# First layer norm's normalising step moved from the Vector engine to the Scalar engine, with a GpSimd-made per-row shift

A Trainium2 kernel in raw Bass, reviewed for correctness before it was run.

## The reference

~~~python
import numpy as np
import jax
import jax.numpy as jnp
def _softmax(x, axis=-1):
    return jax.nn.softmax(x, axis=axis)
def _gelu(x):
    return jax.nn.gelu(x, approximate=True)
def _silu(x):
    return jax.nn.silu(x)
def _sigmoid(x):
    return jax.nn.sigmoid(x)
def _layernorm(x, axis=-1, eps=1e-05):
    m = jnp.mean(x, axis=axis, keepdims=True)
    v = jnp.var(x, axis=axis, keepdims=True)
    return (x - m) / jnp.sqrt(v + eps)
def _scatter_add(tgt, idx, src, axis=0):
    return tgt.at[idx].add(src)
def _segment_sum(src, seg, n):
    return jax.ops.segment_sum(src, seg, n)
kernel_name = 'mk_seq_preln_d1_jaxref_r8_ceba30'
def setup_inputs(seed: int=0):
    np.random.seed(seed)
    _w = jnp.asarray
    def _L0_attn_setup():
        import jax, jax.numpy as jnp
        import numpy as np
        H = 16
        EPS_DEN = 1e-06
        def _decay_scan(x, decay, init):
            xT = jnp.moveaxis(x, 2, 0)
            def step(s, xt):
                s = decay * s + xt
                return (s, s)
            _, ys = jax.lax.scan(step, init, xT)
            return jnp.moveaxis(ys, 0, 2)
        def _phi(z):
            return jax.nn.elu(z) + 1.0
        def _reference_tuple_inner(x, w_qkv, w_out, decay_param):
            B, T, Hid = x.shape
            D = Hid // H
            qkv = x @ w_qkv
            q, k, v = jnp.split(qkv, 3, axis=-1)
            def to_bhtd(t):
                return t.reshape(B, T, H, D).transpose(0, 2, 1, 3)
            q = _phi(to_bhtd(q))
            k = _phi(to_bhtd(k))
            v = to_bhtd(v)
            decay = jax.nn.sigmoid(decay_param).reshape(1, H, 1)
            init = jnp.zeros((B, H, D), dtype=x.dtype)
            running_kv = _decay_scan(k * v, decay, init)
            running_ksum = _decay_scan(k, decay, init)
            den = jnp.clip(jnp.sum(q * running_ksum, axis=-1, keepdims=True), EPS_DEN, None)
            out = q * running_kv / den
            out = out.transpose(0, 2, 1, 3).reshape(B, T, Hid) @ w_out
            new_kv = running_kv[:, :, -1, :]
            new_ksum = running_ksum[:, :, -1, :]
            return (out, new_kv, new_ksum)
        key = jax.random.key(seed)
        k1, k2, k3 = jax.random.split(key, 3)
        x = jax.random.normal(k1, (2, 512, 256), dtype=jnp.float32)
        w_qkv = jax.random.normal(k2, (256, 768), dtype=jnp.float32) * 0.02
        w_out = jax.random.normal(k3, (256, 256), dtype=jnp.float32) * 0.02
        decay_param = jnp.full((H,), 0.95, dtype=jnp.float32)
        return {'x': x, 'w_qkv': w_qkv, 'w_out': w_out, 'decay_param': decay_param}
    _L0_attn_in = _L0_attn_setup()
    def _L0_ffn_setup():
        import jax, jax.numpy as jnp
        import numpy as np
        B, S, H = (1, 64, 256)
        I = 192
        E = 32
        K = 4
        SCALE = 1.8
        key = jax.random.key(seed)
        ks = jax.random.split(key, 9)
        init = lambda k, shape: jax.random.normal(k, shape, jnp.float32) * (1.0 / np.sqrt(shape[-1]))
        return {'x': jax.random.normal(ks[0], (B, S, H), jnp.float32), 'router_w': init(ks[1], (E, H)), 'router_b': jnp.zeros((E,), jnp.float32), 'gate_w': init(ks[2], (E, I, H)), 'up_w': init(ks[3], (E, I, H)), 'down_w': init(ks[4], (E, H, I)), 'shared_gate_w': init(ks[5], (I, H)), 'shared_up_w': init(ks[6], (I, H)), 'shared_down_w': init(ks[7], (H, I))}
    _L0_ffn_in = _L0_ffn_setup()
    _d = {'L0_attn_x': _L0_attn_in['x'], 'L0_attn_w_qkv': _L0_attn_in['w_qkv'], 'L0_attn_w_out': _L0_attn_in['w_out'], 'L0_attn_decay_param': _L0_attn_in['decay_param'], 'L0_ffn_router_w': _L0_ffn_in['router_w'], 'L0_ffn_router_b': _L0_ffn_in['router_b'], 'L0_ffn_gate_w': _L0_ffn_in['gate_w'], 'L0_ffn_up_w': _L0_ffn_in['up_w'], 'L0_ffn_down_w': _L0_ffn_in['down_w'], 'L0_ffn_shared_gate_w': _L0_ffn_in['shared_gate_w'], 'L0_ffn_shared_up_w': _L0_ffn_in['shared_up_w'], 'L0_ffn_shared_down_w': _L0_ffn_in['shared_down_w']}
    _x0 = _d['L0_attn_x']
    _d['L0_attn_x'] = jax.random.normal(jax.random.fold_in(jax.random.key(seed), 1), (8, 512, 256), dtype=_x0.dtype)
    del _x0
    return _d
def reference(L0_attn_x, L0_attn_w_qkv, L0_attn_w_out, L0_attn_decay_param, L0_ffn_router_w, L0_ffn_router_b, L0_ffn_gate_w, L0_ffn_up_w, L0_ffn_down_w, L0_ffn_shared_gate_w, L0_ffn_shared_up_w, L0_ffn_shared_down_w):
    def _L0_attn_ref(x, w_qkv, w_out, decay_param):
        import jax, jax.numpy as jnp
        import numpy as np
        H = 16
        EPS_DEN = 1e-06
        def _decay_scan(x, decay, init):
            xT = jnp.moveaxis(x, 2, 0)
            def step(s, xt):
                s = decay * s + xt
                return (s, s)
            _, ys = jax.lax.scan(step, init, xT)
            return jnp.moveaxis(ys, 0, 2)
        def _phi(z):
            return jax.nn.elu(z) + 1.0
        def _reference_tuple_inner(x, w_qkv, w_out, decay_param):
            B, T, Hid = x.shape
            D = Hid // H
            qkv = x @ w_qkv
            q, k, v = jnp.split(qkv, 3, axis=-1)
            def to_bhtd(t):
                return t.reshape(B, T, H, D).transpose(0, 2, 1, 3)
            q = _phi(to_bhtd(q))
            k = _phi(to_bhtd(k))
            v = to_bhtd(v)
            decay = jax.nn.sigmoid(decay_param).reshape(1, H, 1)
            init = jnp.zeros((B, H, D), dtype=x.dtype)
            running_kv = _decay_scan(k * v, decay, init)
            running_ksum = _decay_scan(k, decay, init)
            den = jnp.clip(jnp.sum(q * running_ksum, axis=-1, keepdims=True), EPS_DEN, None)
            out = q * running_kv / den
            out = out.transpose(0, 2, 1, 3).reshape(B, T, Hid) @ w_out
            new_kv = running_kv[:, :, -1, :]
            new_ksum = running_ksum[:, :, -1, :]
            return (out, new_kv, new_ksum)
        return _reference_tuple_inner(x, w_qkv, w_out, decay_param)[0]
    def _L0_ffn_ref(x, router_w, router_b, gate_w, up_w, down_w, shared_gate_w, shared_up_w, shared_down_w):
        import jax, jax.numpy as jnp
        import numpy as np
        B, S, H = (1, 64, 256)
        I = 192
        E = 32
        K = 4
        SCALE = 1.8
        b, s, h = x.shape
        xf = x.reshape(-1, h).astype(jnp.float32)
        logits = xf @ router_w.T + router_b
        top_vals, top_idx = jax.lax.top_k(logits, K)
        rw = jax.nn.softmax(top_vals, axis=-1) * SCALE
        combine = jnp.einsum('tke,tk->te', jax.nn.one_hot(top_idx, E, dtype=xf.dtype), rw)
        g = jax.nn.silu(jnp.einsum('th,eih->tei', xf, gate_w))
        u = jnp.einsum('th,eih->tei', xf, up_w)
        routed = jnp.einsum('tei,ehi,te->th', g * u, down_w, combine)
        sg = jax.nn.silu(xf @ shared_gate_w.T)
        su = xf @ shared_up_w.T
        shared = sg * su @ shared_down_w.T
        return (routed + shared).reshape(b, s, h)
    x = L0_attn_x
    x = x + _L0_attn_ref(_layernorm(x, axis=-1), L0_attn_w_qkv, L0_attn_w_out, L0_attn_decay_param)
    x = x + _L0_ffn_ref(_layernorm(x, axis=-1), L0_ffn_router_w, L0_ffn_router_b, L0_ffn_gate_w, L0_ffn_up_w, L0_ffn_down_w, L0_ffn_shared_gate_w, L0_ffn_shared_up_w, L0_ffn_shared_down_w)
    return x
_drawn_inputs = setup_inputs
def setup_inputs(seed=0):
    import zlib
    import numpy as np
    out = dict(_drawn_inputs(seed))
    spreads = {'L0_attn_decay_param': (0.949999988079071, 0.6), 'L0_ffn_router_b': (0.0, 0.1)}
    factors = {'L0_attn_w_qkv': 3.524, 'L0_attn_w_out': 3.43}
    for name, (base, spread) in spreads.items():
        noise = np.random.default_rng([zlib.crc32(name.encode()), seed]).standard_normal(out[name].shape)
        drawn = base * np.exp(spread * noise) if base else spread * noise
        out[name] = jnp.asarray(drawn.astype(out[name].dtype))
    for name, factor in factors.items():
        out[name] = (out[name] * factor).astype(out[name].dtype)
    return out
~~~

## The kernel before

This version passed the check below.

Parts that the change does not touch are left out, as marked.

~~~python
import concourse.bass as bass
from concourse import mybir
from contextlib import ExitStack
def moe_block(nc, x, w_qkv, w_out, decay_param, router_w, router_b, gate_w, up_w, down_w,
              shared_gate_w, shared_up_w, shared_down_w, out):
    f32, f16, i32, u32 = mybir.dt.float32, mybir.dt.float16, mybir.dt.int32, mybir.dt.uint32
    ALU = mybir.AluOpType
    ACT = mybir.ActivationFunctionType
    AX = mybir.AxisListType
    P = 128
    NB, S, H = x.shape
    T = NB * S
    NT = T // P
    TS = S // P
    HC = H // P
    HEADS = decay_param.shape[0]
    D = H // HEADS
    E, I, _ = gate_w.shape
    K = 4
    LN_EPS = 1e-5
    DEN_EPS = 1e-6
    IC = I - P
    GU = 2 * I
    GUW = HC * 2 * GU
    DNW = 4 * H
    EW = GUW + DNW
    NE = E + 1
    PREP = 3
    EARLY = PREP * NB
    ROUTED = T * K // P + E
    TILES = ROUTED + NT
    ROUND = 4
    SCALE = 1.8
    xv = x.rearrange("b (j p) h -> b p j h", p=P)
    ctx = ExitStack()
    with ctx:
        def sb(name, shape, dt):
            return ctx.enter_context(nc.sbuf_tensor(name, shape, dt))
        def ps(name, shape, dt=f32):
            return ctx.enter_context(nc.psum_tensor(name, shape, dt))
        def sem(name):
            return ctx.enter_context(nc.semaphore(name))
        xn2_dram = nc.dram_tensor("xn2_scratch", [T, 2 * H], f16, kind="Internal").ap()
        TERMS = K + 1
        y_dram = nc.dram_tensor("y_scratch", [T * TERMS + ROUTED * P, H], f32, kind="Internal").ap()
# ... lines 46 to 50 left out
        W = sb("W", [P, NE * EW], f16)
        LATE = (NE - EARLY) * EW // 2
        late = W[:, EARLY * EW:NE * EW].bitcast(f32)
        ARENA = 8960
# ... lines 55 to 63 left out
        carve = carver(late, LATE)
        xnT = carve(HC * S).rearrange("p (c t) -> p c t", c=HC)
        wqkv_sb = carve(HC * 3 * H).rearrange("p (c n) -> p c n", c=HC)
        wout_sb = carve(HC * H).rearrange("p (c n) -> p c n", c=HC)
        kv = [carve(S) for _ in range(HC)]
        kphi = [carve(S) for _ in range(HC)]
        qks = [carve(S) for _ in range(HC)]
        qphi = [carve(S) for _ in range(HC)]
        ksum = [carve(S) for _ in range(HC)]
        kvsum = [carve(S) for _ in range(HC)]
        attn_words = carve(HC * S)
        attnT = attn_words.rearrange("p (c t) -> p c t", c=HC)
        rden_rows = attn_words.rearrange("p (j h) -> p j h", j=TS)
        xn = carve(TS * H).rearrange("p (j h) -> p j h", j=TS)
        blockones_at = carve(P)
        rden = carve(TS * HEADS)
        carve = carver(arena, ARENA)
        gu_nat = carve(PREP * 3 * H).rearrange("p (e m h) -> p e m h", e=PREP, m=3)
        dn_nat = carve(PREP * HC * (I + IC)).rearrange("p (e c i) -> p e c i", e=PREP, c=HC)
        x_sb = [carve(TS * H).rearrange("p (j h) -> p j h", j=TS) for _ in range(2)]
        x1_sb = carve(TS * H).rearrange("p (j h) -> p j h", j=TS)
        xn2 = x1_sb
        xn2_split = carve(TS * H).bitcast(f16).rearrange("p (j s h) -> p j s h", j=TS, s=2)
        xT2 = [carve(H).bitcast(f16).rearrange("p (s c t) -> p s c t", s=2, c=HC) for _ in range(2)]
        STAGED = PREP * (3 * H + HC * (I + IC))
        carve = carver(arena[:, STAGED:], ARENA - STAGED)
        chosen = [carve(E * NT // 2).bitcast(f16) for _ in range(K)]
        dest = carve(E * NT)
        picked = carve(E * NT)
        wide = [carve(2 * H) for _ in range(2)]
        carve = carver(arena[:, STAGED:], K * E * NT // 2)
        lo_hot = [carve(K * P).rearrange("p (k s) -> p k s", k=K) for _ in range(2)]
        DVE_HOT = K - 1
# ... lines 97 to 172 left out
        consts_loaded = sem("consts_loaded")
        wattn_loaded = sem("wattn_loaded")
        x_loaded = [sem(f"x_loaded{n}") for n in range(2)]
        residual_loaded = sem("residual_loaded")
        wstage_loaded = sem("wstage_loaded")
        x1_stored = sem("x1_stored")
        xn2_stored = sem("xn2_stored")
        setup_pool = sem("setup_pool")
        consts_made = sem("consts_made")
        setup_mm = sem("setup_mm")
        setup_act = sem("setup_act")
        setup_dve = sem("setup_dve")
        ln_stats = [sem(f"ln_stats{n}") for n in range(2)]
        ln_aggr = [sem(f"ln_aggr{n}") for n in range(2)]
        ln_vare = [sem(f"ln_vare{n}") for n in range(2)]
        ln_rstd = [sem(f"ln_rstd{n}") for n in range(2)]
        xn_ready = sem("xn_ready")
        xn_transposed = sem("xn_transposed")
        xnT_ready = sem("xnT_ready")
        k_ready, q_ready, v_ready = sem("k_ready"), sem("q_ready"), sem("v_ready")
        k_acted, q_acted = sem("k_acted"), sem("q_acted")
        kphi_done, kv_done, ksum_done = sem("kphi_done"), sem("kv_done"), sem("ksum_done")
        qphi_done, kvsum_done = sem("qphi_done"), sem("kvsum_done")
        qks_done, qkv_done = sem("qks_done"), sem("qkv_done")
        den_ready = sem("den_ready")
        den_clipped, den_inverted = sem("den_clipped"), sem("den_inverted")
        rden_spread, rden_turned = sem("rden_spread"), sem("rden_turned")
        attn_done = sem("attn_done")
        proj_ready = sem("proj_ready")
        x1_done = sem("x1_done")
        xn2_ready = sem("xn2_ready")
# ... lines 204 to 238 left out
        R_ROUNDS, S_ROUNDS = ROUTED // ROUND, NT // ROUND
        ALL_ROUNDS = R_ROUNDS + S_ROUNDS
# ... lines 241 to 257 left out
        class Step:
            def __init__(self, b, parity, half, before=True, now=True, after=True):
                self.b, self.parity, self.half = b, parity, half
                self.before, self.now, self.after = before, now, after
# ... lines 262 to 271 left out
        SLOTS = [("prep", n) for n in range(3)] + [("xn", c) for c in range(HC)] + [("prep", n) for n in range(3, 6)] \
# ... lines 273 to 284 left out
        def wait_bank(eng, kind, n, st):
# ... lines 286 to 292 left out
            elif slot % 3 < HC:
                eng.wait_ge(*evacuated("xn", slot % 3, -1))
        def load_experts(eng, which):
            routed = PREP if which is not None else E % PREP
            if which is None:
                which = bass.ds(E - routed, routed)
            for src, dst in ((gate_w[which, 0:P], gu_nat[:, 0:routed, 0]), (gate_w[which, P:I], gu_nat[0:IC, 0:routed, 1]),
                             (up_w[which, 0:P - IC], gu_nat[IC:P, 0:routed, 1]), (up_w[which, P - IC:I], gu_nat[:, 0:routed, 2])):
                eng.dma_start(dst, src.rearrange("e p h -> p e h")).then_inc(wstage_loaded, 16)
            for q in range(routed):
                eng.dma_start(dn_nat[:, q, :, 0:I], down_w[which][q:q + 1].rearrange("e (c p) i -> p (e c) i", p=P)).then_inc(wstage_loaded, 16)
            if routed < PREP:
                for src, dst in ((shared_gate_w[0:P], gu_nat[:, routed, 0]), (shared_gate_w[P:I], gu_nat[0:IC, routed, 1]),
                                 (shared_up_w[0:P - IC], gu_nat[IC:P, routed, 1]), (shared_up_w[P - IC:I], gu_nat[:, routed, 2])):
                    eng.dma_start(dst, src).then_inc(wstage_loaded, 16)
                eng.dma_start(dn_nat[:, routed, :, 0:I], shared_down_w.rearrange("(c p) i -> p c i", p=P)).then_inc(wstage_loaded, 16)
        WSTAGE = 16 * (4 + PREP)
        LATE_STEPS = range(NB + 1, -(-NE // PREP))
        LAST_WSTAGE = WSTAGE * LATE_STEPS[-1] + WSTAGE + 16 * 4
        def staged(b):
            return LAST_WSTAGE if isinstance(b, int) and b == LATE_STEPS[-1] else WSTAGE * b + WSTAGE
        WS = 256.0
        @block.sync
        def _(sp):
            def sp_round(i, kind):
# ... lines 318 to 347 left out
                if isinstance(i, int) and i == ALL_ROUNDS:
                    for c in range(ROUND):
                        sp.wait_ge(out_stored[c], 16 * S_ROUNDS)
            sp.dma_start(x_sb[0], xv[0]).then_inc(x_loaded[0], 16)
            sp.dma_start(wqkv_sb, w_qkv.rearrange("(c p) n -> p c n", p=P)).then_inc(wattn_loaded, 16)
            sp.dma_start(x_sb[1], xv[1]).then_inc(x_loaded[1], 16)
            load_experts(sp, bass.ds(0, PREP))
            def step(st):
# ... lines 356 to 382 left out
        def _(pool):
# ... lines 384 to 386 left out
            nc.gpsimd.memset(mhalf[:, :], -0.5).then_inc(consts_made, 1)
            nc.gpsimd.memset(zero[:, :], 0.0).then_inc(consts_made, 1)
            nc.gpsimd.memset(eps[:, :], LN_EPS).then_inc(consts_made, 1)
            pool.wait_ge(setup_pool, 2)
            nc.gpsimd.affine_select(out=ident32[:, :], in_=ident32[:, :], compare_op=ALU.not_equal, fill=1.0,
                                    base=0, pattern=[[-1, P]], channel_multiplier=1).then_inc(consts_made, 1)
            hv = headsel.rearrange("p (h d) -> p h d", d=D)
            nc.gpsimd.affine_select(out=hv, in_=hv, compare_op=ALU.not_equal, fill=1.0,
                                    base=0, pattern=[[-1, HEADS], [0, D]], channel_multiplier=1).then_inc(consts_made, 1)
            pool.wait_ge(consts_made, 6)
            nc.gpsimd.tensor_copy(ident16[:, :], ident32[:, :]).then_inc(consts_made, 1)
            nc.gpsimd.iota(iota_i[:, :], [[1, ROUTED]], base=0, channel_multiplier=0).then_inc(setup_pool, 1)
# ... lines 399 to 402 left out
            nc.gpsimd.iota(gtab[:, 0:K * NT], [[P, K * NT]], base=P, channel_multiplier=1).then_inc(setup_pool, 1)
            pool.wait_ge(setup_pool, 6)
            nc.gpsimd.tensor_copy(iota_e[:, :], iota_i[:, 0:E]).then_inc(route_made, 1)
            nc.gpsimd.tensor_copy(iota_s[:, :], iota_i[:, :]).then_inc(route_made, 1)
# ... lines 407 to 412 left out
            def hold(semaphore, value):
                if not isinstance(value, int):
                    value = pool.to_reg(value)
                    pool.wait_ge(route_made, 9)
                pool.wait_ge(semaphore, value)
            def pool_round(i, kind):
                for c in range(ROUND):
# ... lines 420 to 425 left out
                        nc.gpsimd.indirect_dma_start(y_dram[:, :], bass.IndirectOffsetOnAxis(ap=scur[:, c:c + 1], axis=0), y_sb[c], None).then_inc(y_stored[c], 16)
                for c in range(ROUND):
                    t = ROUND * i + c
                    if kind_of(t - 1, i, kind) == "shared":
                        j, r = t - 1 - ROUTED, (c - 1) % ROUND
                        pool.wait_ge(terms_scaled, j + 1)
                        nc.gpsimd.tensor_tensor(terms[r][:, 1:3], terms[r][:, 1:3], terms[r][:, 3:5], ALU.add).then_inc(pairs_added, 1)
                        pool.wait_ge(pairs_added, j + 1)
                        nc.gpsimd.tensor_tensor(terms[r][:, 1], terms[r][:, 1], terms[r][:, 2], ALU.add).then_inc(terms_added, 1)
            def gather(c):
                nc.gpsimd.indirect_dma_start(xg[c], None, xn2_dram[:, :], bass.IndirectOffsetOnAxis(ap=gcur[:, c:c + 1], axis=0)).then_inc(xg_loaded[c], 16)
            def root(n, b):
                pool.wait_ge(ln_aggr[n], TS * b + TS)
                nc.gpsimd.tensor_tensor(vare[n][:, :], mv[n][:, :, 1], eps[:, :], ALU.add).then_inc(ln_vare[n], 1)
                pool.wait_ge(ln_vare[n], b + 1)
                nc.gpsimd.tensor_tensor(rstd[n][:, :], vare[n][:, :], mhalf[:, :], ALU.pow).then_inc(ln_rstd[n], 1)
            def double_tail(b):
                pool.wait_ge(wstage_loaded, staged(b))
                nc.gpsimd.tensor_tensor(dn_nat[:, :, :, I:I + IC], dn_nat[:, :, :, P:I],
                                        zero[:, :].unsqueeze(1).unsqueeze(1).to_broadcast([P, PREP, HC, IC]), ALU.add).then_inc(tail_doubled, 1)
            def k_sum_product(b, c):
                pool.wait_ge(qphi_done, HC * b + c + 1)
                pool.wait_ge(ksum_done, HC * b + c + 1)
                nc.gpsimd.tensor_tensor(qks[c], qphi[c], ksum[c], ALU.mult).then_inc(qks_done, 1)
            def kv_sum_product(b, c):
                pool.wait_ge(kvsum_done, HC * b + c + 1)
                nc.gpsimd.tensor_tensor(kvsum[c], qphi[c], kvsum[c], ALU.mult).then_inc(qkv_done, 1)
            def step(st):
                b = st.b
                if st.after:
                    root(0, b + 1)
                if st.now:
# ... lines 458 to 463 left out
                if st.before:
                    pool.wait_ge(hi_done, b)
                    nc.gpsimd.tensor_tensor(xn2_split[:, :, 1], xn2, xn2_split[:, :, 0], ALU.subtract).then_inc(split_done, 1)
                if st.now:
                    k_sum_product(b, 1)
# ... lines 469 to 471 left out
            for b in LATE_STEPS:
                double_tail(b)
                for n in range(9):
                    m = 9 * b + n
                    hi, lo, width = w_halves(PREP * b + n // 3, n % 3)
                    pool.wait_ge(prep_hi, m + 1)
                    nc.gpsimd.tensor_tensor(lo, wide[m % 2][:, 0:width], hi, ALU.subtract).then_inc(prep_lo, 1)
            pool.wait_ge(xn2_stored, 16 * NB)
            pool.wait_ge(prep_transposed, 9 * (LATE_STEPS[-1] + 1))
            hold(gcur_done, 1)
            for c in range(ROUND):
# ... lines 483 to 485 left out
        def _(act):
            act.dma_start(decay_in[:, :], decay_param.rearrange("(h o) -> h o", o=1)).then_inc(consts_loaded, 16)
            act.dma_start(rb_row[:, :], router_b.rearrange("(o e) -> o e", o=1)).then_inc(consts_loaded, 16)
            act.dma_start(rw_nat, router_w).then_inc(consts_loaded, 16)
            act.dma_start(wout_sb, w_out.rearrange("(c p) n -> p c n", p=P)).then_inc(wattn_loaded, 16)
            act.wait_ge(setup_mm, 1)
            nc.scalar.activation(decay[:, :], psK[:, 0:HC], ACT.Exp, scale=-1.0).then_inc(setup_act, 1)
            nc.scalar.activation(blockones, psQ[:, 0:P], ACT.Copy).then_inc(setup_act, 1)
            nc.scalar.activation(rb[:, :], psV[:, 0:E], ACT.Copy).then_inc(setup_act, 1)
            nc.scalar.activation(rwT[:, :, 0, :], psD[:, 0, 0:HC * E].rearrange("p (c e) -> p c e", c=HC), ACT.Copy).then_inc(setup_act, 1)
            def act_round(i, kind):
                for c in range(ROUND):
                    t = ROUND * i + c
                    if kind_of(t, i, kind):
                        act.wait_ge(gu_ready, t + 1)
                        nc.scalar.activation(gate[c % 2], psG[c % 2][:, 0:I], ACT.Silu, scale=1 / WS).then_inc(silu_done, 1)
                    if kind_of(t - 1, i, kind):
                        u = (c - 1) % 2
                        act.wait_ge(a_turned, t)
                        nc.scalar.activation(aT_hi[u], psA[u][:, 0:P], ACT.Copy).then_inc(aT_hi_done, 1)
                        nc.scalar.activation(aT_tail[u][0:IC], psA[u][0:IC, P:2 * P], ACT.Copy).then_inc(aT_hi_done, 1)
                    if kind_of(t - 2, i, kind) == "routed":
                        u = c % 2
                        y = (c - 2) % ROUND
                        act.wait_ge(y_ready, t - 1)
                        if kind or t - 2 >= ROUND:
                            act.wait_ge(y_stored[y], 16 * (i if c >= 2 else i - 1))
                        nc.scalar.activation(y_sb[y], psY[u], ACT.Copy, scale=1 / WS).then_inc(y_done, 1)
                        nc.scalar.activation(scur[:, y:y + 1], stab[:, bass.ds(t - 2, 1)], ACT.Copy).then_inc(scur_done, 1)
                    if kind_of(t - 1, i, kind) == "shared":
                        j, r = t - 1 - ROUTED, (c - 1) % ROUND
                        act.wait_ge(terms_loaded[r], 16 * ((i if c >= 1 else i - 1) - R_ROUNDS + 1))
                        for k in range(1, K):
                            last = nc.scalar.activation(terms[r][:, k], terms[r][:, k], ACT.Copy, scale=share[:, bass.ds(j, 1), k])
                        last.then_inc(terms_scaled, 1)
            def xn_out(b):
                for c in range(HC):
                    act.wait_ge(xn_transposed, HC * b + c + 1)
                    nc.scalar.activation(xnT[:, c, :], bank_of("xn", c)[:, :], ACT.Copy).then_inc(xnT_ready, 1)
            def prep_out(b, n):
                act.wait_ge(prep_transposed, 9 * b + n + 1)
                dst, _, width = w_halves(PREP * b + n // 3, n % 3)
                nc.scalar.activation(dst, bank_of("prep", n)[:, 0:width], ACT.Copy, scale=WS).then_inc(prep_hi, 1)
            def k_parts(b, c):
                act.wait_ge(k_ready, HC * b + c + 1)
                nc.scalar.activation(kv[c], psK[:, :], ACT.Exp)
                nc.scalar.activation(kphi[c], psK[:, :], ACT.Relu).then_inc(k_acted, 1)
            def q_parts(b, c):
                act.wait_ge(q_ready, HC * b + c + 1)
                nc.scalar.activation(qks[c], psQ[:, :], ACT.Exp)
                nc.scalar.activation(qphi[c], psQ[:, :], ACT.Relu).then_inc(q_acted, 1)
            def step(st):
                b = st.b
                if st.before and st.after:
                    act.wait_ge(xn_ready, TS * b)
                    act.dma_start(x_sb[1 - st.parity], xv[bass.ds(b + 1, 1)].rearrange("o p j h -> p (o j) h")).then_inc(x_loaded[1 - st.parity], 16)
                if st.now:
                    k_parts(b, 0)
                if st.before:
                    act.wait_ge(den_inverted, b)
                    nc.scalar.activation(attn_words.rearrange("p (n d) -> p n d", d=D), rden[:, :].unsqueeze(2).to_broadcast([P, TS * HEADS, D]), ACT.Copy).then_inc(rden_spread, 1)
                if st.now:
                    q_parts(b, 0)
                    k_parts(b, 1)
                prep_out(b, 0)
                if st.now:
                    q_parts(b, 1)
                prep_out(b, 1)
                if st.before:
                    act.wait_ge(xn2_ready, TS * b)
                    if not st.now:
                        act.wait_ge(xn2_stored, 16 * (b - 1))
                    nc.scalar.activation(xn2_split[:, :, 0], xn2, ACT.Copy).then_inc(hi_done, 1)
                prep_out(b, 2)
                if st.after:
                    xn_out(b + 1)
                prep_out(b, 3)
                prep_out(b, 4)
                prep_out(b, 5)
                if st.before:
                    for j in range(TS):
                        act.wait_ge(xn2_transposed, TS * (b - 1) + j + 1)
                        nc.scalar.activation(xT2[j % 2].rearrange("p s c t -> p (s c t)"),
                                             bank_of("xn2", j)[:, 0:H].bitcast(f16), ACT.Copy).then_inc(xT2_ready, 1)
                for n in range(6, 9):
                    prep_out(b, n)
            xn_out(0)
            steps(act, step)
            act.wait_ge(share_shifted, 1)
            nc.scalar.activation(share[:, :, :], share[:, :, :], ACT.Exp).then_inc(share_exp, 1)
            def late_out(b, n):
                m = 9 * b + n
                hi, _, width = w_halves(PREP * b + n // 3, n % 3)
                act.wait_ge(prep_transposed, m + 1)
                if m >= 9 * LATE_STEPS[0] + 2:
                    act.wait_ge(prep_lo, m - 1)
                nc.scalar.activation(wide[m % 2][:, 0:width], psT[n % 3][:, 0:width], ACT.Copy, scale=WS)
                nc.scalar.activation(hi, psT[n % 3][:, 0:width], ACT.Copy, scale=WS).then_inc(prep_hi, 1)
            def hot(j, parity):
                k = K - 1
                if not (isinstance(j, int) and j < 2):
                    act.wait_ge(placed, K * j - K)
                nc.scalar.activation(last_hi_hot[parity], iota_s[:, :], ACT.Abs, bias=minus_hi[:, k, bass.ds(j, 1)]).then_inc(distances, 1)
                act.wait_ge(distances, j + 1)
                nc.scalar.activation(last_hi_hot[parity], last_hi_hot[parity], ACT.Relu, bias=number[:, bass.ds(K * j + k, 1)],
                                     scale=minus_number[:, bass.ds(K * j + k, 1)]).then_inc(act_hot_done, 1)
            for n in range(9):
                late_out(LATE_STEPS[0], n)
            act.wait_ge(slots_ready, 2)
            hot(0, 0)
            for n in range(9):
                hot(n + 1, (n + 1) % 2)
                late_out(LATE_STEPS[1], n)
            with act.Fori(5, NT // 2) as i:
                hot(2 * i, 0)
                hot(2 * i + 1, 1)
            rounds(act, act_round)
        @block.vector
        def _(dve):
            def norm_stats(n, src, b):
                for j in range(TS):
                    nc.vector.bn_stats(stats[n][:, j], src[:, j]).then_inc(ln_stats[n], 1)
                wait_apart(dve, ln_stats[n], TS * b + TS)
                for j in range(TS):
                    nc.vector.bn_aggr(mv[n][:, j], stats[n][:, j]).then_inc(ln_aggr[n], 1)
            dve.wait_ge(x_loaded[0], 16)
            norm_stats(0, x_sb[0], 0)
            dve.wait_ge(setup_act, 4)
            nc.vector.tensor_scalar(decay[:, :], decay[:, :], 1.0, None, ALU.add).then_inc(setup_dve, 1)
            nc.vector.tensor_tensor(rwT[:, :, 1, :], psD[:, 0, 0:HC * E].rearrange("p (c e) -> p c e", c=HC),
                                    rwT[:, :, 0, :], ALU.subtract).then_inc(setup_dve, 1)
            dve.wait_ge(setup_dve, 2)
            nc.vector.memset(logits[:, :, :], 0.0).then_inc(logits_done, 1)
            nc.vector.reciprocal(decay[:, :], decay[:, :]).then_inc(setup_dve, 1)
            dve.wait_ge(setup_dve, 3)
            def norm(n, dst, src, b, done):
                dve.wait_ge(ln_rstd[n], b + 1)
                for j in range(TS):
                    nc.vector.tensor_scalar(dst[:, j], src[:, j], mv[n][:, j, 0:1], rstd[n][:, j:j + 1],
                                            ALU.subtract, ALU.mult).then_inc(done, 1)
            def phi(b, c):
                n = HC * b + c
# ... lines 628 to 631 left out
                dve.wait_ge(kphi_done, n + 1)
                nc.vector.tensor_tensor_scan(ksum[c], decay[:, c:c + 1].to_broadcast([P, S]), kphi[c], 0.0, ALU.mult, ALU.add).then_inc(ksum_done, 1)
            def k_times_v(b, c):
                dve.wait_ge(v_ready, HC * b + c + 1)
                if not (isinstance(b, int) and b == 0):
                    dve.wait_ge(attn_done, HC * b)
                nc.vector.tensor_tensor(kv[c], psV[:, :], kphi[c], ALU.mult).then_inc(kv_done, 1)
            def kv_sum(b, c):
                dve.wait_ge(kv_done, HC * b + c + 1)
                nc.vector.tensor_tensor_scan(kvsum[c], decay[:, c:c + 1].to_broadcast([P, S]), kv[c], 0.0, ALU.mult, ALU.add).then_inc(kvsum_done, 1)
            def prep_out(b, n):
                dve.wait_ge(prep_hi, 9 * b + n + 1)
                hi, dst, width = w_halves(PREP * b + n // 3, n % 3)
                nc.vector.scalar_tensor_tensor(dst, bank_of("prep", n)[:, 0:width], WS, hi, ALU.mult, ALU.subtract).then_inc(prep_lo, 1)
            def step(st):
                b = st.b
# ... lines 648 to 652 left out
                if st.after:
                    dve.wait_ge(x_loaded[1 - st.parity], 16 * ((st.half if st.parity == 0 else st.half + 1) + 1))
                    norm_stats(0, x_sb[1 - st.parity], b + 1)
                if st.before:
                    for c in range(HC):
                        if c == 0:
                            dve.wait_ge(rden_turned, b)
                            dve.wait_ge(qkv_done, HC * b)
                        nc.vector.tensor_tensor(attnT[:, c, :], kvsum[c], psD[:, c, :], ALU.mult).then_inc(attn_done, 1)
                if st.now:
                    phi(b, 0)
                    k_times_v(b, 0)
                if st.before:
                    for h in range(2):
                        if h == 0:
                            dve.wait_ge(residual_loaded, 16 * b)
                        dve.wait_ge(proj_ready, 2 * (b - 1) + h + 1)
                        nc.vector.tensor_tensor(x1_sb[:, 2 * h:2 * h + 2], psD[:, h, :].rearrange("p (j h) -> p j h", h=H),
                                                x1_sb[:, 2 * h:2 * h + 2], ALU.add).then_inc(x1_done, 1)
                    dve.wait_ge(x1_done, 2 * b)
                    norm_stats(1, x1_sb, b - 1)
                if st.after:
                    dve.wait_ge(xn_transposed, HC * b + HC)
                    norm(0, xn, x_sb[1 - st.parity], b + 1, xn_ready)
                if st.now:
                    kv_sum(b, 0)
                prep_out(b, 0)
                if st.before:
                    dve.wait_ge(x1_stored, 16 * b)
                    norm(1, xn2, x1_sb, b - 1, xn2_ready)
                for n in range(1, 6):
                    prep_out(b, n)
                if st.now:
                    phi(b, 1)
                    k_times_v(b, 1)
                    kv_sum(b, 1)
                if st.before:
                    dve.wait_ge(logits_ready, TS * b)
                    nc.vector.tensor_tensor(logits[:, :, :], psD[:, 0, 0:TS * E].rearrange("p (j e) -> p j e", e=E),
                                            rb[:, :].unsqueeze(1).to_broadcast([P, TS, E]), ALU.add).then_inc(logits_done, 1)
                for n in range(6, 9):
                    prep_out(b, n)
# ... lines 695 to 709 left out
            def dispatch():
# ... lines 711 to 715 left out
                link(v.tensor_copy(share_sum[:, :], topv[:, :, 0]))
                v.tensor_tensor(share[:, :, :], topv[:, :, :], share_sum[:, :].unsqueeze(2).to_broadcast([P, NT, K]), ALU.subtract).then_inc(share_shifted, 1)
                for k in range(K):
                    v.tensor_tensor(chosen[k].rearrange("p (e j) -> p e j", e=E), topi[:, :, k].unsqueeze(1).to_broadcast([P, E, NT]),
                                    iota_e[:, :].unsqueeze(2).to_broadcast([P, E, NT]), ALU.is_equal).then_inc(chosen_done, 1)
                dve.wait_ge(ranks_ready, 1)
                link(v.tensor_tensor_scan(dest, one[:, :].to_broadcast([P, E * NT]), psD[:, :, :].rearrange("p a b -> p (a b)"), 0.0, ALU.mult, ALU.add))
# ... lines 723 to 745 left out
                link(v.scalar_tensor_tensor(lo, hi, -float(P), flat, ALU.mult, ALU.add))
                v.tensor_scalar(rest[:, 0:K * NT], hi, -1.0, None, ALU.mult).then_inc(slots_ready, 1)
                v.tensor_scalar(minus_number, number[:, :], -1.0, None, ALU.mult).then_inc(slots_ready, 1)
                for n in range(2):
                    v.tensor_scalar((counts, shift)[n][:, :], tile_end[:, :], row[:, n:n + 1], None, ALU.is_le, ALU.add, accum_out=owner[:, n:n + 1]).then_inc(owner_done, 1)
                dve.wait_ge(owner_turned, 1)
                v.memset(owner_i[:, 0:2], 0)
                v.tensor_scalar(owner_i[:, 2:], psD[0:1, 0, 0:ROUTED], float(E - 1), float(EW), ALU.min, ALU.mult).then_inc(owner_ready, 1)
                def hot(j, parity, first):
                    col = bass.ds(j, 1)
                    if not first:
# ... lines 757 to 759 left out
                    for k in range(DVE_HOT):
                        n = K * j + k
                        if not (first and j == 0):
                            dve.wait_ge(placed, n - K + 1)
                        v.tensor_scalar(hi_hot[k], iota_s[:, :], slot_hi[:, k, col], number[:, bass.ds(n, 1)], ALU.is_equal, ALU.mult).then_inc(hot_done, 1)
                hot(0, 0, True)
                hot(1, 1, True)
# ... lines 767 to 788 left out
                link(v.reciprocal(share_sum[:, :], share_sum[:, :]))
                v.scalar_tensor_tensor(share[:, :, :], share[:, :, :], SCALE, share_sum[:, :].unsqueeze(2).to_broadcast([P, NT, K]), ALU.mult, ALU.mult).then_inc(share_done, 1)
                dve.wait_ge(share_done, 1)
            def turn_out(tile, c, kind):
# ... lines 793 to 796 left out
            def dve_round(i, kind):
                if isinstance(i, int) and i == 0:
                    turn_out(0, 0, None)
                for c in range(ROUND):
# ... lines 801 to 803 left out
                    if kind_of(t - 2, i, kind) == "shared":
                        j, r = t - 2 - ROUTED, (c - 2) % ROUND
                        dve.wait_ge(terms_added, j + 1)
                        nc.vector.scalar_tensor_tensor(terms[r][:, 0], terms[r][:, 0], share[:, bass.ds(j, 1), 0], terms[r][:, 1], ALU.mult, ALU.add).then_inc(o_started, 1)
                    if kind_of(t, i, kind):
                        dve.wait_ge(silu_done, t + 1)
                        nc.vector.scalar_tensor_tensor(act32[c % 2], psG[c % 2][:, I:GU], 1 / WS, gate[c % 2], ALU.mult, ALU.mult).then_inc(a_done, 1)
                    if kind_of(t - 1, i, kind):
                        u = (c - 1) % 2
                        dve.wait_ge(aT_hi_done, 2 * t)
                        nc.vector.tensor_tensor(aT_lo[u], psA[u][:, 0:P], aT_hi[u], ALU.subtract)
                        nc.vector.tensor_tensor(aT_tail[u][IC:P], psA[u][0:IC, P:2 * P], aT_tail[u][0:IC], ALU.subtract).then_inc(aT_lo_done, 1)
                    if kind_of(t - 2, i, kind) == "shared":
                        j, r = t - 2 - ROUTED, (c - 2) % ROUND
                        if kind or j >= ROUND:
                            dve.wait_ge(out_stored[r], 16 * ((i if c >= 2 else i - 1) - R_ROUNDS))
                        dve.wait_ge(o_started, j + 1)
                        dve.wait_ge(y_ready, t - 1)
                        nc.vector.scalar_tensor_tensor(o_sb[r], psY[c % 2], 1 / WS, terms[r][:, 0], ALU.mult, ALU.add).then_inc(o_done, 1)
            norm(0, xn, x_sb[0], 0, xn_ready)
            steps(dve, step)
            dispatch()
            rounds(dve, dve_round)
        @block.tensor
        def _(pe):
            pe.wait_ge(consts_made, 7)
            pe.wait_ge(consts_loaded, 48)
            for c in range(HC):
                nc.tensor.matmul(psK[:, c:c + 1], headsel[:, c * P:(c + 1) * P], decay_in[:, :], start=True, stop=True)
            nc.tensor.matmul(psQ[:, 0:P], headsel[:, 0:P], headsel[:, 0:P], start=True, stop=True)
            nc.tensor.matmul(psV[:, 0:E], ones_row, rb_row[:, :], start=True, stop=True)
            for c in range(HC):
                last = nc.tensor.transpose(psD[:, 0, c * E:(c + 1) * E], rw_nat[:, c * P:(c + 1) * P], ident32[0:E, 0:E])
            last.then_inc(setup_mm, 1)
            def xn_in(b):
                pe.wait_ge(xn_ready, TS * b + TS)
                for c in range(HC):
                    for j in range(TS):
                        last = nc.tensor.transpose(bank_of("xn", c)[:, j * P:(j + 1) * P], xn[:, j, c * P:(c + 1) * P], ident32[:, :])
                    last.then_inc(xn_transposed, 1)
            def prep_in(st, n, late=False):
                if n == 0:
# ... lines 846 to 862 left out
            def late_and_dispatch():
# ... lines 864 to 878 left out
                last.then_inc(owner_turned, 1)
                def hot(j, parity, first=False, last=False):
                    for k in range(K):
                        if k < DVE_HOT:
                            pe.wait_ge(hot_done, DVE_HOT * j + k + 1)
                        else:
                            pe.wait_ge(act_hot_done, j + 1)
                        nc.tensor.matmul(psV[:, 0:ROUTED], lo_hot[parity][:, k], hi_hot[k] if k < DVE_HOT else last_hi_hot[parity], start=(first and k == 0), stop=(last and k == K - 1)).then_inc(placed, 1)
                hot(0, 0, first=True)
                assert len(LATE_STEPS) == 2
# ... lines 889 to 1034 left out
_INS = ['L0_attn_x', 'L0_attn_w_qkv', 'L0_attn_w_out', 'L0_attn_decay_param', 'L0_ffn_router_w', 'L0_ffn_router_b',
        'L0_ffn_gate_w', 'L0_ffn_up_w', 'L0_ffn_down_w', 'L0_ffn_shared_gate_w', 'L0_ffn_shared_up_w', 'L0_ffn_shared_down_w']
_OUTS = [((8, 512, 256), 'float32')]
def kernel(**inputs):
# ... lines 1039 to 1044 left out
    for name in _INS:
        a = _np.ascontiguousarray(inputs[name])
        arrays[f"in_{name}_dram"] = a
        args.append(nc.dram_tensor(f"in_{name}_dram", a.shape, _mybir.dt.from_np(a.dtype), kind="ExternalInput").ap())
    for i, (shape, dtype) in enumerate(_OUTS):
        dt = _mybir.dt.from_np(_np.dtype(dtype))
        args.append(nc.dram_tensor(f"out_{i}_dram", shape, dt, kind="ExternalOutput").ap())
# ... lines 1052 to 1056 left out
~~~

## The change

The change takes the four `tensor_scalar` instructions per batch of the first layer norm off the Vector engine, which carries most of each attention step. The Scalar engine now writes `xn` as `Identity(rstd * x + shift)`. GpSimd, which already computes `rstd`, also computes `shift = -mean * rstd` into a small carved buffer, `ln_shift`. Two new semaphores, `shift_made` and `shift_ready`, order the new producer and consumer, and the existing `xn_ready` is now raised by the Scalar engine.

~~~diff
--- before.py
+++ after.py
@@ -75,8 +75,9 @@
         attnT = attn_words.rearrange("p (c t) -> p c t", c=HC)
         rden_rows = attn_words.rearrange("p (j h) -> p j h", j=TS)
         xn = carve(TS * H).rearrange("p (j h) -> p j h", j=TS)
         blockones_at = carve(P)
+        ln_shift = carve(TS)
         rden = carve(TS * HEADS)
         carve = carver(arena, ARENA)
         gu_nat = carve(PREP * 3 * H).rearrange("p (e m h) -> p e m h", e=PREP, m=3)
         dn_nat = carve(PREP * HC * (I + IC)).rearrange("p (e c i) -> p e c i", e=PREP, c=HC)
@@ -184,8 +185,9 @@
         setup_dve = sem("setup_dve")
         ln_stats = [sem(f"ln_stats{n}") for n in range(2)]
         ln_aggr = [sem(f"ln_aggr{n}") for n in range(2)]
         ln_vare = [sem(f"ln_vare{n}") for n in range(2)]
+        shift_made, shift_ready = sem("shift_made"), sem("shift_ready")
         ln_rstd = [sem(f"ln_rstd{n}") for n in range(2)]
         xn_ready = sem("xn_ready")
         xn_transposed = sem("xn_transposed")
         xnT_ready = sem("xnT_ready")
@@ -437,9 +439,16 @@
             def root(n, b):
                 pool.wait_ge(ln_aggr[n], TS * b + TS)
                 nc.gpsimd.tensor_tensor(vare[n][:, :], mv[n][:, :, 1], eps[:, :], ALU.add).then_inc(ln_vare[n], 1)
                 pool.wait_ge(ln_vare[n], b + 1)
+                if n == 0 and not (isinstance(b, int) and b == 0):
+                    pool.wait_ge(xn_ready, TS * b)
                 nc.gpsimd.tensor_tensor(rstd[n][:, :], vare[n][:, :], mhalf[:, :], ALU.pow).then_inc(ln_rstd[n], 1)
+                if n == 0:
+                    pool.wait_ge(ln_rstd[n], b + 1)
+                    nc.gpsimd.tensor_tensor(ln_shift, mv[n][:, :, 0], rstd[n][:, :], ALU.mult).then_inc(shift_made, 1)
+                    pool.wait_ge(shift_made, b + 1)
+                    nc.gpsimd.tensor_tensor(ln_shift, zero[:, :].to_broadcast([P, TS]), ln_shift, ALU.subtract).then_inc(shift_ready, 1)
             def double_tail(b):
                 pool.wait_ge(wstage_loaded, staged(b))
                 nc.gpsimd.tensor_tensor(dn_nat[:, :, :, I:I + IC], dn_nat[:, :, :, P:I],
                                         zero[:, :].unsqueeze(1).unsqueeze(1).to_broadcast([P, PREP, HC, IC]), ALU.add).then_inc(tail_doubled, 1)
@@ -525,8 +534,12 @@
             def prep_out(b, n):
                 act.wait_ge(prep_transposed, 9 * b + n + 1)
                 dst, _, width = w_halves(PREP * b + n // 3, n % 3)
                 nc.scalar.activation(dst, bank_of("prep", n)[:, 0:width], ACT.Copy, scale=WS).then_inc(prep_hi, 1)
+            def first_norm(b, src):
+                act.wait_ge(shift_ready, b + 1)
+                for j in range(TS):
+                    nc.scalar.activation(xn[:, j], src[:, j], ACT.Identity, scale=rstd[0][:, j:j + 1], bias=ln_shift[:, j:j + 1]).then_inc(xn_ready, 1)
             def k_parts(b, c):
                 act.wait_ge(k_ready, HC * b + c + 1)
                 nc.scalar.activation(kv[c], psK[:, :], ACT.Exp)
                 nc.scalar.activation(kphi[c], psK[:, :], ACT.Relu).then_inc(k_acted, 1)
@@ -546,8 +559,11 @@
                     nc.scalar.activation(attn_words.rearrange("p (n d) -> p n d", d=D), rden[:, :].unsqueeze(2).to_broadcast([P, TS * HEADS, D]), ACT.Copy).then_inc(rden_spread, 1)
                 if st.now:
                     q_parts(b, 0)
                     k_parts(b, 1)
+                if st.after:
+                    act.wait_ge(xn_transposed, HC * b + HC)
+                    first_norm(b + 1, x_sb[1 - st.parity])
                 prep_out(b, 0)
                 if st.now:
                     q_parts(b, 1)
                 prep_out(b, 1)
@@ -568,8 +584,9 @@
                         nc.scalar.activation(xT2[j % 2].rearrange("p s c t -> p (s c t)"),
                                              bank_of("xn2", j)[:, 0:H].bitcast(f16), ACT.Copy).then_inc(xT2_ready, 1)
                 for n in range(6, 9):
                     prep_out(b, n)
+            first_norm(0, x_sb[0])
             xn_out(0)
             steps(act, step)
             act.wait_ge(share_shifted, 1)
             nc.scalar.activation(share[:, :, :], share[:, :, :], ACT.Exp).then_inc(share_exp, 1)
@@ -604,8 +621,10 @@
         def _(dve):
             def norm_stats(n, src, b):
                 for j in range(TS):
                     nc.vector.bn_stats(stats[n][:, j], src[:, j]).then_inc(ln_stats[n], 1)
+                if n == 0 and not (isinstance(b, int) and b == 0):
+                    dve.wait_ge(shift_ready, b)
                 wait_apart(dve, ln_stats[n], TS * b + TS)
                 for j in range(TS):
                     nc.vector.bn_aggr(mv[n][:, j], stats[n][:, j]).then_inc(ln_aggr[n], 1)
             dve.wait_ge(x_loaded[0], 16)
@@ -670,11 +689,8 @@
                         nc.vector.tensor_tensor(x1_sb[:, 2 * h:2 * h + 2], psD[:, h, :].rearrange("p (j h) -> p j h", h=H),
                                                 x1_sb[:, 2 * h:2 * h + 2], ALU.add).then_inc(x1_done, 1)
                     dve.wait_ge(x1_done, 2 * b)
                     norm_stats(1, x1_sb, b - 1)
-                if st.after:
-                    dve.wait_ge(xn_transposed, HC * b + HC)
-                    norm(0, xn, x_sb[1 - st.parity], b + 1, xn_ready)
                 if st.now:
                     kv_sum(b, 0)
                 prep_out(b, 0)
                 if st.before:
@@ -819,9 +835,8 @@
                             dve.wait_ge(out_stored[r], 16 * ((i if c >= 2 else i - 1) - R_ROUNDS))
                         dve.wait_ge(o_started, j + 1)
                         dve.wait_ge(y_ready, t - 1)
                         nc.vector.scalar_tensor_tensor(o_sb[r], psY[c % 2], 1 / WS, terms[r][:, 0], ALU.mult, ALU.add).then_inc(o_done, 1)
-            norm(0, xn, x_sb[0], 0, xn_ready)
             steps(dve, step)
             dispatch()
             rounds(dve, dve_round)
         @block.tensor
~~~

## The check

The check is the build for the chip, then a run in the instruction-level simulator with its race detector on. The run must end, and the outputs must be finite and agree with the reference within bounds. The ways it can end:

A. it passes
B. a data race: two accesses to the same memory (SBUF, PSUM or DRAM) that nothing orders, a PSUM bank conflict among them
C. a semaphore race: a wait that different increments can meet, or an increment or clear that is not ordered with a wait and can change what the wait sees
D. deadlock or hang: instructions wait on each other for ever, whether the build finds the cycle, the simulator stops, or the run times out
E. NaN or inf turns up in an output or on the way
F. wrong values: finite, but they differ from the reference by more than the check allows
G. a read of memory that was never written or still holds another tile's data, or an access out of bounds
H. the build refuses the kernel: no space, an operand or instruction that the hardware rules do not allow, or a check of the builder such as low-precision accumulation
I. the chip stops the program with an error

## The review, before the run

**Space.** The late region holds `LATE` = 9·2560/2 = 11520 words. The carves summed to 11456, and `carve(TS)` makes 11460. `ln_shift` sits at words 11392–11395, inside expert 32. That expert is written only in late step 10, long after the last `first_norm(7)`. The late `hi` writes follow on ACT behind its waits on `prep_transposed`. Pool's `lo` writes wait on `prep_hi`.

**`ln_shift` and `rstd[0]`.** Pool writes both and ACT reads both.
- Read after write: `act.wait_ge(shift_ready, b + 1)`. `shift_ready` rises once per `root(0, b)`.
- Write after read: `pool.wait_ge(xn_ready, TS * b)` precedes the `pow`, and 4·b means norms 0..b−1 are finished.
- Inside Pool, `ln_rstd` and `shift_made` separate the dependent instructions. The in-place subtract overlaps its input exactly.

**`mv[0]`.** DVE's `bn_aggr(b)` must follow Pool's mean read for b−1. `dve.wait_ge(shift_ready, b)` gives that.

**`stats[0]`.** The new wait comes after `bn_stats`, so `bn_stats(b+1)` against `bn_aggr(b)` needs another argument.
- In steady state DVE has passed `prep_out(b-1, 0)`. Its `prep_hi` comes after ACT's `first_norm(b)`, which depends on `ln_aggr`.
- At start-up, `dve.wait_ge(setup_dve, 3)` follows `bn_aggr(0)` in DVE's in-order stream.

**`xn`.** `act.wait_ge(xn_transposed, HC * b + HC)` guards the overwrite for b+1. PE still waits for `TS * b + TS`, and each batch still adds 4.

**`x_sb`.** The reload in step b waits for `xn_ready >= TS * b`, which is norm b−1, the last user of that buffer. The earlier `bn_stats` is covered through `ln_aggr`, Pool, `shift_ready` and ACT. ACT never waits on `x_loaded`, but the same chain covers the DMA.

**Order lost by removing DVE's norm.** This place deserves the least trust.
- `xn_ready` used to tell PE that DVE had finished `k_times_v(b, 0)` and the `x1` adds. The xn transposes use slots 3 and 4, so their banks must also wait for prep 0 and 1 to be evacuated by DVE. DVE's `prep_out(b, 0)` comes later than the removed norm and covers the same work. The PE step itself is not shown.
- At start-up PE no longer learns through `xn_ready` that DVE has read `psD` for `rwT`. The next apparent `psD` write is the denominator product, which needs `qks_done`, then `qphi_done`, hence DVE past its setup.
- DVE lost `ln_rstd[0] >= b+2`. Its later overwrites of `kvsum` and `ksum` are protected by `dve.wait_ge(qkv_done, HC * b)`.

**Deadlock.** ACT in step b waits for `root(0, b+1)`, the first Pool work of that step.
- That root needs `norm_stats(0, ..., b+1)`, early in DVE's step.
- It also needs `first_norm(b)`, from ACT's previous step.
- For b ≥ 1, ACT has already waited on `den_inverted`, so DVE is not held on the denominator.
- The `xn_transposed` wait was already met by `xn_out(b)`.
- PE reaches `xn_in(b+1)` only after prep 0 is evacuated. That already required the Q0 and K1 products ACT consumes before the new code. No cycle appears.
- For batch 0, the existing `root(0, 0)` must precede the steps. The old DVE norm depended on it too.

**Semaphores.** Each changed semaphore has one incrementing engine and only rises. Maxima are `shift_ready` 8 and `xn_ready` 32.

**Operands.** The Trainium skill's "ScalarE: Activation LUTs" page gives func(scale·in + bias) with per-partition pointers for both, and lists identity as a filler function in every table set. `rstd[0][:, j:j+1]` and `ln_shift[:, j:j+1]` are [128,1] fp32. `zero[:, :].to_broadcast([P, TS])` matches existing uses.

**Numerics.** `x*rstd - mean*rstd` replaces `(x - mean)*rstd`. The inputs are unit normal with means near 0, so cancellation is negligible. A near-tied top-4 choice could flip at around 1e-6, but the earlier version carried the same exposure.

Chances: A 86%, B 5%, C 1%, D 3%, E 0.5%, F 2%, G 0.5%, H 1.5%, I 0.5%.

Forecast: A

## The result

The version passed the check.

## An earlier try

An earlier version of this change failed with a data race:

~~~text
RaceCondition: Single-core race (core 0)
WRITE(mv0) without proper synchronization with prior op READ(mv0) which is Pool instruction #28, but this WRITE is only synchronized with Pool instructions through #14.
Prior Instruction I-474 :  PL TensorTensor wait:S[ln_aggr0]>=4 out=[dt.float32@vare0_set:[[4, 128], [1, 4]]] in=[dt.float32@mv0_set+1:[[8, 128], [2, 4]], dt.float32@eps_set:[[4, 128], [1, 4]]] op=AluOpType.add  update:S[ln_vare0]++1
Current Instruction I-2088 : DVE BNStatsAggregate out=[dt.float32@mv0_set:[[8, 128], [1, 2]]] in=[dt.float32@stats0_set:[[24, 128], [1, 6]]]  update:S[ln_aggr0]++1
~~~

From that version to this one:

~~~diff
--- before.py
+++ after.py
@@ -434,18 +434,20 @@
                         nc.gpsimd.tensor_tensor(terms[r][:, 1:3], terms[r][:, 1:3], terms[r][:, 3:5], ALU.add).then_inc(pairs_added, 1)
                         pool.wait_ge(pairs_added, j + 1)
                         nc.gpsimd.tensor_tensor(terms[r][:, 1], terms[r][:, 1], terms[r][:, 2], ALU.add).then_inc(terms_added, 1)
             def gather(c):
                 nc.gpsimd.indirect_dma_start(xg[c], None, xn2_dram[:, :], bass.IndirectOffsetOnAxis(ap=gcur[:, c:c + 1], axis=0)).then_inc(xg_loaded[c], 16)
             def root(n, b):
                 pool.wait_ge(ln_aggr[n], TS * b + TS)
                 nc.gpsimd.tensor_tensor(vare[n][:, :], mv[n][:, :, 1], eps[:, :], ALU.add).then_inc(ln_vare[n], 1)
                 pool.wait_ge(ln_vare[n], b + 1)
+                if n == 0 and not (isinstance(b, int) and b == 0):
+                    pool.wait_ge(xn_ready, TS * b)
                 nc.gpsimd.tensor_tensor(rstd[n][:, :], vare[n][:, :], mhalf[:, :], ALU.pow).then_inc(ln_rstd[n], 1)
                 if n == 0:
                     pool.wait_ge(ln_rstd[n], b + 1)
                     nc.gpsimd.tensor_tensor(ln_shift, mv[n][:, :, 0], rstd[n][:, :], ALU.mult).then_inc(shift_made, 1)
                     pool.wait_ge(shift_made, b + 1)
                     nc.gpsimd.tensor_tensor(ln_shift, zero[:, :].to_broadcast([P, TS]), ln_shift, ALU.subtract).then_inc(shift_ready, 1)
             def double_tail(b):
                 pool.wait_ge(wstage_loaded, staged(b))
                 nc.gpsimd.tensor_tensor(dn_nat[:, :, :, I:I + IC], dn_nat[:, :, :, P:I],
@@ -614,18 +616,20 @@
             with act.Fori(5, NT // 2) as i:
                 hot(2 * i, 0)
                 hot(2 * i + 1, 1)
             rounds(act, act_round)
         @block.vector
         def _(dve):
             def norm_stats(n, src, b):
                 for j in range(TS):
                     nc.vector.bn_stats(stats[n][:, j], src[:, j]).then_inc(ln_stats[n], 1)
+                if n == 0 and not (isinstance(b, int) and b == 0):
+                    dve.wait_ge(shift_ready, b)
                 wait_apart(dve, ln_stats[n], TS * b + TS)
                 for j in range(TS):
                     nc.vector.bn_aggr(mv[n][:, j], stats[n][:, j]).then_inc(ln_aggr[n], 1)
             dve.wait_ge(x_loaded[0], 16)
             norm_stats(0, x_sb[0], 0)
             dve.wait_ge(setup_act, 4)
             nc.vector.tensor_scalar(decay[:, :], decay[:, :], 1.0, None, ALU.add).then_inc(setup_dve, 1)
             nc.vector.tensor_tensor(rwT[:, :, 1, :], psD[:, 0, 0:HC * E].rearrange("p (c e) -> p c e", c=HC),
                                     rwT[:, :, 0, :], ALU.subtract).then_inc(setup_dve, 1)
~~~

## Which parts matter

Each of these was run through the same check:

- the change without its part at lines 550 to 572 (from `prep_out(b, 0)`) of the kernel before: deadlocked ("DeadlockException: Deadlock detected! / simulate(): machine quiescent with 67 timeline(s) still parked — deadlock: /   core 0 I-2072: parked on SemWait { wait: SyncWait { sync_type: semaphore, id: 129, ant_name: Some("k_acted"), wait_mode: sem_ge_imm, wait_value: Some(1), wait_reg: None }, receive_overhead_ns: 7 }")

## Why

The riskiest place is the shared mean and variance buffer `mv[0]`. DVE writes it with `bn_aggr`, and Pool reads it in `root`: first the variance for `vare`, then the mean for `ln_shift`.

In the kernel before, DVE's `norm` waited with `dve.wait_ge(ln_rstd[n], b + 1)`. That put DVE behind Pool's variance read before the next batch's `bn_aggr`. The call `norm(0, xn, x_sb[0], 0, xn_ready)` stood before `steps(dve, step)`, so it covered batch 0. Moving the normalisation to ACT removed this wait from DVE.

The earlier try shows the result. The Pool read has `wait:S[ln_aggr0]>=4`, and `TS * b + TS` is 4 only for b = 0, so it is the add in `root(0, 0)`. The unordered write is a DVE `BNStatsAggregate` to `mv0`; the first one after batch 0 belongs to batch 1.

The passing version adds `dve.wait_ge(shift_ready, b)`. `root(0, b)` raises `shift_ready` once, at its end, after both reads of `mv[0]`: `ln_vare` and `shift_made` chain them to the last subtract. A count of b therefore means that roots 0 to b−1 have finished with the buffer.

The mirror hazard is on `rstd[0]` and `ln_shift`, which Pool writes and ACT now reads. `ln_aggr` by itself no longer proves that `rstd[0]` has been read, because the reader has left DVE. For b = 1, no printed wait keeps DVE's `bn_aggr` behind ACT's `first_norm(0)`. The line `pool.wait_ge(xn_ready, TS * b)` restores the order: 4·b increments mean that norms 0 to b−1 are done. The earlier try lacked this line too, but its report names only `mv0`. A version with just one of the two waits was not run. A wait for `TS * b + TS` here would close a cycle, since those increments need the `shift_ready` that Pool has yet to raise (not run).

`xn_ready` now has ACT as its only source. The run without the calls to `first_norm` agrees with this: both insertions, in `step` and before `xn_out(0)`, fall within the part left out.
- On PE, `pe.wait_ge(xn_ready, TS * b + TS)` comes before the transposes that raise `xn_transposed`.
- On ACT, `xn_out(0)` comes before `steps(act, step)`, which contains `k_parts` and its `k_acted` increment.
- Without ACT's norm, PE waits for `xn_ready` and ACT waits for PE. The reported waiter on `k_acted` >= 1 waits for ACT.

The remaining buffers hold by reading.
- `xn` is overwritten for b+1 after `act.wait_ge(xn_transposed, HC * b + HC)`. ACT's own `xn_out(b)` had already waited for that count.
- `x_sb[1 - st.parity]` is reloaded after `act.wait_ge(xn_ready, TS * b)`, and ACT issues that load at the top of the step, before the `first_norm` that needs it. A load issued after `first_norm` would leave ACT waiting for its own DMA (not run).
- `ln_shift` occupies words 11392 to 11395 of the late region's 11520, and that region's carves sum to 11460. Those words belong to expert 32, which is written only in late step 10.

The formula `rstd * x + (-mean * rstd)` replaces `(x - mean) * rstd`, and the outputs agreed within bounds.

The evidence does not settle which PE waits protect the banks of the xn transposes, since those lines are not printed. It also does not show how large the numeric margin is.

## On a chip

The pass leaves open whether ACT's `Identity` and Pool's `pow` round on a chip as they do in the simulator, which matters if two router logits nearly tie; no chip run is shown. The Trainium skill's page "ScalarE: Activation LUTs" gives scale and bias as one fused multiply-add with a single rounding, measured on trn2. Whether moving the work from DVE to ACT saves time is also open, since nothing shown times it.

## The review in hindsight

The forecast was right. The step that decided it was "DVE's `bn_aggr(b)` must follow Pool's mean read for b−1. `dve.wait_ge(shift_ready, b)` gives that." This is the ordering whose absence made the earlier try race. The companion step, that `pool.wait_ge(xn_ready, TS * b)` precedes the `pow`, closed the other direction. The review also listed orders lost when DVE's norm went away, which is the right question for a move between engines.

There is one real gap, in the deadlock part. It says that the root "needs `norm_stats(0, ..., b+1)`, early in DVE's step", but does not follow that step to its `x_loaded` wait. For b ≥ 1 the load that meets this wait is issued by ACT, the engine being tested for a stall. That cycle stays open because `act.dma_start(x_sb[1 - st.parity], ...)` stands above `first_norm` in the same `step`. The printed ACT code shows that order, so the conclusion stands.

## What to carry to other kernels

When an operation moves to another engine, list every wait that leaves the old engine with it. Ask which buffers those waits also protected from being overwritten: the earlier try raced on `mv0` because the removed norm had carried the wait that put DVE behind Pool's read of batch 0. Then check the producers of the operation's inputs, since a semaphore from the old reader's engine by itself no longer proves that the new reader has finished. Where the moved operation is the only source of a semaphore, follow its waiters through every engine.
